# A change to a kernel

A Trainium2 kernel in raw Bass. Each change is traced through the code before it is run; then its result is given, and at the end why.

## The inputs

From the reference program:

~~~python
kernel_name = 'mk_gnn_resnorm_d4_gnn_r32_6ced99'
~~~

The reference program's inputs, by name, type and shape:

~~~text
x: float32 [50000, 128]
src: int32 [25000]
dst: int32 [25000]
edge_type_2: int32 [25000]
edge_type_4: int32 [25000]
L0_gnn_W_rel: float32 [4, 128, 128]
L0_gnn_att_src_rel: float32 [4, 8, 16]
L0_gnn_att_dst_rel: float32 [4, 8, 16]
L0_gnn_bias_rel: float32 [4, 128]
L0_gnn_W_self: float32 [128, 128]
L0_gnn_W_cross: float32 [128, 128]
L0_gnn_att_src_lang: float32 [8, 16]
L0_gnn_att_dst_lang: float32 [8, 16]
L0_gnn_bias_lang: float32 [128]
L1_gnn_W2: float32 [128]
L1_gnn_W3: float32 [128]
L2_gnn_eW1: float32 [3, 2, 256, 64]
L2_gnn_eb1: float32 [3, 2, 64]
L2_gnn_eW2: float32 [3, 2, 64, 32]
L2_gnn_eb2: float32 [3, 2, 32]
L2_gnn_nW1: float32 [3, 192, 64]
L2_gnn_nb1: float32 [3, 64]
L2_gnn_nW2: float32 [3, 64, 128]
L2_gnn_nb2: float32 [3, 128]
L3_gnn_hyperedge_weight: float32 [10000]
L3_gnn_W1: float32 [128, 128]
L3_gnn_b1: float32 [128]
L3_gnn_gamma: float32 [128]
L3_gnn_beta: float32 [128]
L3_gnn_W2: float32 [128, 128]
L3_gnn_b2: float32 [128]
~~~

## The kernel

This version passes the check below. Parts that the changes do not touch are left out, as marked.

~~~python
from contextlib import ExitStack
import numpy as np
import concourse.bass as bass
from concourse import mybir
F32 = mybir.dt.float32
I32 = mybir.dt.int32
BF16 = mybir.dt.bfloat16
ALU = mybir.AluOpType
ACT = mybir.ActivationFunctionType
AX = mybir.AxisListType
P = 128
N = 50000
E = 25000
H5 = 10000
C = 128
# ... lines 16 to 18 left out
U = 4
CH = P * U
NC = -(-E // CH)
EP = NC * CH
NT = EP // P
NP = N // CH
RP, RC = 98, EP // 98
HI = -(-(N + 1) // P)
NOWHERE = 1 << 20
# ... lines 28 to 31 left out
class Phase:
    def __init__(self, nc, name):
        self.nc, self.name, self.stack, self.sems = nc, name, ExitStack(), []
# ... lines 35 to 42 left out
    def sb(self, name, shape, dtype=F32):
        return self.stack.enter_context(self.nc.sbuf_tensor(f"{self.name}_{name}", shape, dtype))
    def ps(self, name, shape=(P, CH)):
        return self.stack.enter_context(self.nc.psum_tensor(f"{self.name}_{name}", list(shape), F32))
    def sem(self, name):
        self.sems.append(self.nc.alloc_semaphore(f"{self.name}_{name}"))
        return self.sems[-1]
# ... lines 50 to 56 left out
def gate(eng, sem, value, passed):
    eng.wait_ge(sem, value)
    eng.sem_inc(passed, 1)
def chunk(flat, i):
    return flat[bass.ds(i * CH, CH)].rearrange("(p u) -> p u", u=U)
def rows(flat, i, parts=P):
    return flat[bass.ds(i * CH, CH)].rearrange("(a e) -> a e", a=1).to_broadcast([parts, CH])
def slot(wide, u):
    return wide[:, u::U]
def gather(pool, tile, table, index, u, done):
    pool.indirect_dma_start(out=tile[:, u, :], out_offset=None, in_=table,
                            in_offset=bass.IndirectOffsetOnAxis(ap=index[:, u:u + 1], axis=0)).then_inc(done, 16)
def scatter(pool, table, tile, index, u, done, last_row):
# ... lines 70 to 76 stand in the diff
            return [ph.sb(f"{name}{k}", shape, dtype) for k in both]
        rec = ph.sb("rec", [P, NT, 4], I32)
        keyi, digit = two("keyi", [P, NT], I32), two("digit", [P, NT], I32)
        key, hi, lo = two("key", [P, NT]), two("hi", [P, NT]), two("lo", [P, NT])
# ... lines 81 to 84 left out
        ident = ph.sb("ident", [P, P])
        ident_b = ph.sb("ident_b", [P, P], BF16)
        ones = ph.sb("ones", [P, HI])
        lob, hib = two("lob", [P, U, P], BF16), two("hib", [P, U, HI], BF16)
        loT = two("loT", [P, CH])
        same = [ph.sb(f"same{j}", [P, CH]) for j in range(U)]
# ... lines 91 to 96 stand in the diff
        ps_place = [ph.ps(f"ps_place{k}") for k in both]
        ps_look = [[ph.ps(f"ps_look{k}{q}") for q in range(2)] for k in both]
        ps_loT = [ph.stack.enter_context(nc.psum_tensor(f"sort_ps_loT{k}", [P, 2 * CH], BF16)) for k in both]
        s = {x: ph.sem(x) for x in ("loaded", "ones", "sentinel", "sent_out", "passed", "digits")}
# ... lines 101 to 105 left out
        def _(sp):
            sp.dma_start(rec[:], records.rearrange("(t p) f -> p t f", p=P)).then_inc(s["loaded"], 16)
            sp.dma_start(iota[:], const["iota"][:, 0:HI]).then_inc(s["loaded"], 16)
            sp.dma_start(tri[:], const["tri"]).then_inc(s["loaded"], 16)
# ... lines 110 to 119 stand in the diff
                        sp.wait_ge(s[f"rank{k}"], g)
                    sp.dma_start(keys_of[k][:], rows(const["dst_src"][k], g)).then_inc(s[f"keys_of{k}"], 16)
            steps(sp, NC, position)
        @block.vector
        def _(dve):
# ... lines 125 to 128 left out
            dve.tensor_copy(ident_b[:], ident[:]).then_inc(s["ones"], 1)
# ... lines 130 to 166 left out
            def position(g, first):
# ... lines 168 to 171 left out
                for k in both:
# ... lines 173 to 175 left out
                    for j in range(U):
# ... lines 177 to 191 left out
                        dve.tensor_tensor_reduce(hit[j][:], ps_look[k][j % 2][:, 0:HI], hib[k][:, j, :], 1.0, 0.0,
                                                 ALU.mult, ALU.add, looked[k][:, j:j + 1]).then_inc(s[f"looked{k}"], 1)
# ... lines 194 to 204 stand in the diff
        def _(pe):
            pe.wait_ge(s["loaded"], 16 * 5)
# ... lines 207 to 254 left out
            steps(act, NC, position)
# ... lines 256 to 290 stand in the diff
            sp.wait_ge(s["ready"], 1)
            for n in names + fl:
                sp.dma_start(flat[n].rearrange("(p k) -> p k", p=RP), f[n][:]).then_inc(s["stored"], 16)
# ... lines 294 to 335 stand in the diff
            sp.dma_start(flat["ones"].rearrange("(p k) -> p k", p=P), ones_row[:]).then_inc(s["out"], 16)
            sp.wait_ge(s["out"], 16)
            for j in range(7):
# ... lines 339 to 363 stand in the diff
                    dve.wait_ge(s["summed"], j)
# ... lines 365 to 372 stand in the diff
            dve.tensor_scalar(b["gap"][:], b["pos"][:], -1.0, 1.0, ALU.mult, ALU.add)
            dve.tensor_tensor(b["safe"][:], b["weight"][:], b["pos"][:], ALU.mult).then_inc(s["step"], 1)
# ... lines 375 to 381 stand in the diff
            dve.tensor_tensor(b["inv_w"][:], b["safe"][:], b["pos"][:], ALU.mult).then_inc(s["ready"], 1)
class Norm:
    def __init__(self, ph, name, eps, tiles=1):
        self.stats = ph.sb(f"{name}_stats", [P, tiles * U, 6])
        self.mv = ph.sb(f"{name}_mv", [P, tiles * U, 2])
        self.root = ph.sb(f"{name}_root", [P, tiles * U])
        self.rstd = ph.sb(f"{name}_rstd", [P, tiles * U])
        self.eps = eps
        self.s_stats, self.s_mv, self.s_root, self.s_rstd, self.s_passed = (
            ph.sem(f"{name}_{x}") for x in ("stats", "mv", "root", "rstd", "passed"))
    def statistics(self, dve, srcs, i):
        for k, src in enumerate(srcs):
# ... lines 394 to 409 left out
    def normalize(self, dve, out, src, done, k=0):
# ... lines 411 to 420 left out
        ident = ph.sb("ident", [P, P])
# ... lines 422 to 432 left out
        x, u, x1, x2, u3, x3, u4, x4 = (tiles(n, [P, U, C]) for n in ("x", "u", "x1", "x2", "u3", "x3", "u4", "x4"))
# ... lines 434 to 436 left out
        hid = tiles("hid", [65, CH])
# ... lines 438 to 463 left out
        loads = [(ident[:], w["ident"]), (wself[:], w["W_self"]), (b1[:], w["nb1"]), (b2c[:], w["nb2"]),
                 (bias[:], w["bias_lang"].rearrange("(a b c) -> a b c", a=1, b=1).to_broadcast([P, U, C])),
                 (b2[:], w["b2"].rearrange("(a b c) -> a b c", a=1, b=1).to_broadcast([P, U, C]))]
# ... lines 467 to 475 left out
                def load(g, k):
                    if not first:
                        sp.wait_ge(s["xT_ps"], g - W + 1)
                    sp.dma_start(x[k][:], at(w["x"], g)).then_inc(s_x[k], 16)
# ... lines 480 to 610 left out
            dve.tensor_tensor(wplus[:], wself[:], ident[:], ALU.add).then_inc(s["ready"], 1)
# ... lines 612 to 622 left out
                def residual(g, k):
                    dve.wait_ge(s["h_ps2"], g + 1)
                    dve.tensor_tensor(u3[k][:], wide(ps_a[k]), x2[k][:], ALU.add).then_inc(s["u3"], 1)
                def add_b2(g, k):
                    dve.wait_ge(s["x3"], g + 1)
                    dve.tensor_tensor(u4[k][:], x3[k][:], b2[:], ALU.add).then_inc(s["u4"], 1)
# ... lines 629 to 656 left out
class Stream:
    def __init__(self, ph, name, table, index, ps, after=None):
        self.table, self.flat, self.ps = table, index, ps
        self.index = ph.sb(f"{name}_index", [P, U], I32)
        self.tile = ph.sb(f"{name}_tile", [P, U, C])
        self.s_index, self.s_rows, self.s_turned, self.s_T = (
            ph.sem(f"{name}_{x}") for x in ("index", "rows", "turned", "T"))
        self.T = ph.sb(f"{name}_T", [P, CH])
    def load_index(self, sp, i, first):
        if not first:
            sp.wait_ge(self.s_turned, i)
        sp.dma_start(self.index[:], chunk(self.flat, i)).then_inc(self.s_index, 16)
    def fetch(self, pool, i, first, s_passed):
        if not first:
            gate(pool, self.s_turned, i, s_passed)
        gate(pool, self.s_index, 16 * (i + 1), s_passed)
        for u in range(U):
            gather(pool, self.tile, self.table, self.index, u, self.s_rows)
    def turn(self, pe, i, first, ident, busy=None):
        pe.wait_ge(self.s_rows, 16 * U * (i + 1))
        if busy is not None:
            pe.wait_ge(*busy)
        for u in range(U):
            ins = pe.transpose(slot(self.ps, u), self.tile[:, u, :], ident[:])
        ins.then_inc(self.s_turned, 1)
    def copy_out(self, act, i, first, free=None):
        act.wait_ge(self.s_turned, i + 1)
        if free is not None:
# ... lines 685 to 692 stand in the diff
    def load_index(self, sp, i, first):
# ... lines 694 to 699 stand in the diff
        for u in range(U):
            scatter(pool, self.table, self.tile, self.index, u, self.s_put, self.last_row)
# ... lines 702 to 719 stand in the diff
            st.fetch(pool, i, first, s_passed)
        if more:
            more(i, first)
    for i in range(ahead):
        fetch(i, i == 0)
    with pool.Fori(ahead, NC) as i:
        fetch(i, False)
        for put in puts:
            put.put(pool, i - ahead, s_passed)
    for i in range(NC - ahead, NC):
        for put in puts:
# ... lines 731 to 739 stand in the diff
        eps = ph.sb("eps", [P, 1])
        run = ph.sb("run", [P, CH])
        prod = ph.sb("prod", [P, CH])
        msg = ph.sb("msg", [P, CH])
        agg = ph.sb("agg", [P, CH])
# ... lines 745 to 753 stand in the diff
        block = ph.block()
# ... lines 755 to 778 stand in the diff
                if not first:
                    pe.wait_ge(put.s_made, i)
# ... lines 781 to 784 left out
        @block.scalar
# ... lines 786 to 792 stand in the diff
        def _(dve):
            dve.memset(eps[:], EPS)
# ... lines 795 to 807 stand in the diff
                dve.wait_ge(s["att"], i + 1)
                if not first:
                    dve.wait_ge(s["carry"], i)
# ... lines 811 to 817 stand in the diff
                if not first:
                    dve.wait_ge(s["out"], i)
                dve.tensor_tensor(both[:], agg[:], dst.T[:], ALU.add).then_inc(s["both"], 1)
                dve.wait_ge(s["out"], i + 1)
                norm.statistics(dve, [ps_out[:].rearrange("p (u c) -> p u c", u=U)], i)
                norm.inverse(dve, i)
# ... lines 824 to 833 stand in the diff
        eb2 = ph.sb("eb2", [64, 1])
        n1m = ph.sb("n1m", [64, 64])
        n1h = ph.sb("n1h", [P, 64])
# ... lines 837 to 843 stand in the diff
        msg = ph.sb("msg", [64, CH])
        agg = ph.sb("agg", [64, CH])
        carry = ph.sb("carry", [64, 1])
        mean = ph.sb("mean", [64, CH])
        hid = ph.sb("hid", [65, CH])
# ... lines 849 to 872 stand in the diff
        late = [(e2[0:64, 0:32], w["eW2"][l, 0]), (e2[64:128, 32:64], w["eW2"][l, 1])]
        if last:
# ... lines 875 to 877 left out
        def _(sp):
            for d, f in loads:
                sp.dma_start(d, f).then_inc(s["weights"], 16)
            sp.wait_ge(s["ready"], 1)
            for d, f in late:
# ... lines 883 to 931 stand in the diff
                pe.matmul(ps_z[:], e1[0][:], src.T[:], start=True, stop=False)
                pe.wait_ge(dst.s_T, i + 1)
# ... lines 934 to 942 left out
                pe.matmul(ps_hid[0:64, :], n1m[:], mean[:], start=False, stop=True).then_inc(s["hid_ps"], 1)
                pe.wait_ge(s["hid"], i + 1)
# ... lines 945 to 958 stand in the diff
                act.activation(z[:], ps_z[:], ACT.Relu, bias=eb1[:, 0:1]).then_inc(s["z"], 1)
                act.wait_ge(s["hid_ps"], i + 1)
# ... lines 961 to 972 left out
        def _(dve):
            dve.memset(e2[:], 0.0)
            dve.memset(eps[:], EPS)
            dve.memset(hid[64:65, :], 1.0)
            dve.memset(carry[:], 0.0).then_inc(s["ready"], 1)
# ... lines 978 to 985 stand in the diff
                if not first:
                    dve.wait_ge(s["carry"], i)
                dve.tensor_tensor_scan(agg[:], run[:], msg[:], carry[:, 0:1], ALU.mult, ALU.add).then_inc(s["agg"], 1)
                dve.wait_ge(s["agg"], i + 1)
                dve.tensor_copy(carry[:], agg[:, CH - 1:CH]).then_inc(s["carry"], 1)
                if not first:
                    dve.wait_ge(s["hid_ps"], i)
# ... lines 993 to 1003 stand in the diff
                    put.free(dve, i, first)
# ... lines 1005 to 1008 left out
                    dve.tensor_tensor(u4[:], put.tile[:], b2[:], ALU.add).then_inc(s["u4"], 1)
# ... lines 1010 to 1015 left out
def hyper_edges(nc, name, source, w_name, target, w, flat, affine=None):
    with Phase(nc, name) as ph:
        ident = ph.sb("ident", [P, P])
        wt = ph.sb("wt", [P, C])
        ac = ph.sb("ac", [P, 2])
        run = ph.sb("run", [P, CH])
        inv = ph.sb("inv", [P, CH])
        agg = ph.sb("agg", [P, CH])
        carry = ph.sb("carry", [P, 1])
        mean = ph.sb("mean", [P, CH])
        zero = ph.sb("zero", [1, C])
        ps_src, ps_out = ph.ps("ps_src"), ph.ps("ps_out")
        src = Stream(ph, "src", source, flat["src_d"], ps_src)
        put = Put(ph, "put", target, flat["put_d"], H5 - 1)
        s = {n: ph.sem(n) for n in ("weights", "ready", "masks", "agg", "carry", "mean", "aff", "out", "passed",
                                    "zeroed")}
# ... lines 1032 to 1050 left out
            pool_steps(pool, (src,), (put,), s["passed"])
# ... lines 1052 to 1086 left out
                dve.tensor_tensor_scan(agg[:], run[:], ps_src[:], carry[:, 0:1], ALU.mult, ALU.add).then_inc(s["agg"], 1)
                dve.wait_ge(s["agg"], i + 1)
                dve.tensor_copy(carry[:], agg[:, CH - 1:CH]).then_inc(s["carry"], 1)
# ... lines 1090 to 1096 left out
        ident = ph.sb("ident", [P, P])
        run = ph.sb("run", [P, CH])
        inv = ph.sb("inv", [P, CH])
        agg = ph.sb("agg", [P, CH])
        carry = ph.sb("carry", [P, 1])
        g = ph.sb("g", [P, CH])
        ps_src, ps_out = ph.ps("ps_src"), ph.ps("ps_out")
        src = Stream(ph, "src", source, flat["dst_s"], ps_src)
        put = Put(ph, "put", tab["out"] if final else target, flat["put_s"], N - 1)
        s = {n: ph.sem(n) for n in ("weights", "ready", "masks", "agg", "carry", "g", "out", "passed",
                                    "gl", "bn", "step", "affine", "stats")}
# ... lines 1108 to 1113 left out
            u4 = ph.sb("u4", [P, U, C])
# ... lines 1115 to 1117 left out
            last = ph.sb("last", [P, CH])
# ... lines 1119 to 1150 left out
            pool_steps(pool, (src, res) if final else (src,), (put,), s["passed"])
# ... lines 1152 to 1188 left out
                dve.tensor_tensor_scan(agg[:], run[:], ps_src[:], carry[:, 0:1], ALU.mult, ALU.add).then_inc(s["agg"], 1)
                dve.wait_ge(s["agg"], i + 1)
                dve.tensor_copy(carry[:], agg[:, CH - 1:CH]).then_inc(s["carry"], 1)
# ... lines 1192 to 1235 left out
def fold_attention(nc, w, att):
    with Phase(nc, "fold") as ph:
# ... lines 1238 to 1243 left out
        ps = ph.ps("ps")
        s = {n: ph.sem(n) for n in ("weights", "blocks", "ps", "done")}
# ... lines 1246 to 1260 left out
        def _(pe):
            pe.wait_ge(s["blocks"], 1)
            at = 0
# ... lines 1264 to 1266 left out
            for m, q in ((wct, 2 * R), (wst, 2 * R), (wst, 2 * R + 1)):
# ... lines 1268 to 1274 stand in the diff
        ident = ph.sb("ident", [P, P])
# ... lines 1276 to 1292 left out
        has, hneg = ([ph.sb(f"{n}{b}", [P, U, RH]) for b in range(2)] for n in ("has", "hneg"))
        dmax, rdT = (ph.sb(n, [P, U, RH]) for n in ("dmax", "rdT"))
        y = [ph.sb(f"y{b}", [P, CH]) for b in range(2)]
        py = ph.sb("py", [P, CH])
# ... lines 1297 to 1309 left out
        hw = ph.sb("hw", [P, NC, U])
# ... lines 1311 to 1317 stand in the diff
                 "mx", "lg5", "lge", "sm", "rs", "alpha", "mixed", "outc", "x_ps", "x_copy", "outb", "u0", "passed",
# ... lines 1319 to 1323 left out
        loads = [(ident[:], w["ident"]), (wrel[:], w["W_rel"]), (wcross[:], w["W_cross"]), (wself[:], w["W_self"]),
# ... lines 1325 to 1366 left out
            pool_steps(pool, (src, dst), (put,), s["passed"], weights, AHEAD)
# ... lines 1368 to 1713 left out
def graph_layers(nc, w, out):
    def dram(name, shape, dtype=F32):
        return nc.dram_tensor(name, shape, dtype).ap()
    tab = {n: dram(f"t_{n}", [N, C]) for n in ("x1", "x2", "h1", "h2", "x3")}
    tab |= {"x": w["x"], "out": out}
# ... lines 1719 to 1739 stand in the diff
    nodes_of_edges(nc, "l3d", edge_tab[1], None, w, tab, flat, affine)
def layouts(i):
    a = np.ascontiguousarray
    dst_src = np.stack([i["dst"], i["src"]]).astype(np.int32)
    records = np.stack([i["dst"], i["src"], i["edge_type_4"], i["edge_type_2"]], axis=1).astype(np.int32)
# ... lines 1745 to 1749 left out
    return {
# ... lines 1751 to 1754 left out
        "iota": np.tile(np.arange(CH, dtype=np.float32), (P, 1)),
# ... lines 1756 to 1761 stand in the diff
        "W_rel": a(i["L0_gnn_W_rel"].transpose(1, 0, 2)),
# ... lines 1763 to 1799 left out
    return run(nc, [arrays], core_ids=[0]).results[0]["out"]
~~~

## The check

Each version is built for the chip and then run in the instruction-level simulator with its race detector on. The run must end, and the outputs must be finite and agree with the reference within bounds. A version can fail by a data race, a semaphore race, a deadlock, NaN or inf, wrong values, a read of memory that it has not written, or a refusal by the build. The simulator fills memory that was never written with NaN and refuses most reads of bytes that still belong to an earlier tile.

## Change 1, to the kernel above

~~~diff
--- before.py
+++ after.py
@@ -70,7 +70,7 @@
     pool.indirect_dma_start(out=table, out_offset=bass.IndirectOffsetOnAxis(ap=index[:, u:u + 1], axis=0),
                             in_=tile[:, u, :], in_offset=None, bounds_check=last_row,
                             oob_is_err=False).then_inc(done, 16)
-def sort_edges(nc, records, const, by_dst, by_src):
+def sort_edges(nc, records, const, by_dst, by_src, from_last):
     both = range(2)
     with Phase(nc, "sort") as ph:
         def two(name, shape, dtype=F32):
@@ -91,6 +91,7 @@
         hit = [ph.sb(f"hit{j}", [P, HI]) for j in range(U)]
         rank, looked, posf = two("rank", [P, U]), two("looked", [P, U]), two("posf", [P, U])
         pos, recst = two("pos", [P, U], I32), two("recst", [P, U, 4], I32)
+        pos_last = ph.sb("pos_last", [P, U], I32)
         place = two("place", [P, HI])
         total, ends = two("total", [P, HI]), two("ends", [P, HI])
         sent = ph.sb("sent", [1, 4], I32)
@@ -110,10 +111,10 @@
             sp.dma_start(low[:, CH - P:CH], const["tri_low"]).then_inc(s["loaded"], 16)
             sp.dma_start(ident[:], const["ident"]).then_inc(s["loaded"], 16)
             sp.wait_ge(s["sentinel"], 1)
-            for ordered in (by_dst, by_src):
+            for ordered in (by_dst, by_src, from_last):
                 sp.dma_start(ordered[0:1, :], sent[:]).then_inc(s["sent_out"], 16)
                 sp.dma_start(ordered[EP + 1:EP + 2, :], sent[:]).then_inc(s["sent_out"], 16)
-            sp.wait_ge(s["sent_out"], 64)
+            sp.wait_ge(s["sent_out"], 96)
             def position(g, first):
                 for k in both:
                     if not first:
@@ -194,11 +195,13 @@
                     dve.wait_ge(s[f"looked{k}"], (g + 1) * U)
                     dve.wait_ge(s[f"rank{k}"], g + 1)
                     if not first:
-                        dve.wait_ge(s[f"scattered{k}"], 16 * U * g)
+                        dve.wait_ge(s[f"scattered{k}"], 16 * U * (2 - k) * g)
                     dve.scalar_tensor_tensor(out=posf[k][:], in0=looked[k][:], scalar=1.0, in1=rank[k][:],
                                              op0=ALU.add, op1=ALU.add).then_inc(s[f"posf{k}"], 1)
                     dve.tensor_copy(recst[k][:], rec[:, bass.ds(g * U, U), :])
                     dve.wait_ge(s[f"posf{k}"], g + 1)
+                    if k == 0:
+                        dve.tensor_scalar(pos_last[:], posf[k][:], -1.0, float(EP + 1), ALU.mult, ALU.add)
                     dve.tensor_copy(pos[k][:], posf[k][:]).then_inc(s[f"pos{k}"], 1)
             steps(dve, NC, position)
         @block.tensor
@@ -256,35 +259,34 @@
         @block.gpsimd
         def _(pool):
             def position(g, first):
-                for k, ordered in enumerate((by_dst, by_src)):
+                for k, targets in enumerate((((by_dst, pos[0]), (from_last, pos_last)), ((by_src, pos[1]),))):
                     gate(pool, s[f"pos{k}"], g + 1, s["passed"])
-                    for j in range(U):
-                        pool.indirect_dma_start(out=ordered, out_offset=bass.IndirectOffsetOnAxis(ap=pos[k][:, j:j + 1], axis=0),
-                                                in_=recst[k][:, j, :], in_offset=None).then_inc(s[f"scattered{k}"], 16)
+                    for ordered, at in targets:
+                        for j in range(U):
+                            pool.indirect_dma_start(
+                                out=ordered, out_offset=bass.IndirectOffsetOnAxis(ap=at[:, j:j + 1], axis=0),
+                                in_=recst[k][:, j, :], in_offset=None).then_inc(s[f"scattered{k}"], 16)
             steps(pool, NC, position)
             for k in both:
-                pool.wait_ge(s[f"scattered{k}"], 16 * NT)
-def derive_orders(nc, by_dst, by_src, flat):
+                pool.wait_ge(s[f"scattered{k}"], 16 * NT * (2 - k))
+def derive_orders(nc, tables, flat):
     with Phase(nc, "orders") as ph:
         s = {x: ph.sem(x) for x in ("loaded", "step", "ready", "stored")}
-        cur, prev, nxt, f = {}, {}, {}, {}
-        for o in "ds":
-            cur[o] = ph.sb(f"cur_{o}", [RP, RC, 4], I32)
-            prev[o] = ph.sb(f"prev_{o}", [RP, RC, 4], I32)
-            nxt[o] = ph.sb(f"next_{o}", [RP, RC, 4], I32)
-        names = ["src_d", "dst_d", "put_d", "src_s", "dst_s", "put_s"]
+        f, goes_on = {}, {}
+        cur, prev, nxt = ({o: ph.sb(f"{name}_{o}", [RP, RC, 4], I32) for o in "drs"} for name in ("cur", "prev", "next"))
+        names = ["src_d", "dst_d", "put_d", "src_r", "put_r", "src_s", "dst_s", "put_s"]
         for n in names:
             f[n] = ph.sb(n, [RP, RC], I32)
-        fl = ["run_d", "run_s", "last_s", "rel_d", "kind0_d", "kind1_d", "reset_d"]
+        fl = ["run_d", "run_r", "run_s", "last_s", "rel_d", "kind0_d", "kind1_d", "kind0_r", "kind1_r", "reset_d"]
         for n in fl:
             f[n] = ph.sb(n, [RP, RC])
-        goes_on = ph.sb("goes_on", [RP, RC])
-        goes_on2 = ph.sb("goes_on2", [RP, RC])
+        for o in "drs":
+            goes_on[o] = ph.sb(f"goes_on_{o}", [RP, RC])
         real = ph.sb("real", [RP, RC])
         block = ph.block()
         @block.sync
         def _(sp):
-            for o, rec in (("d", by_dst), ("s", by_src)):
+            for o, rec in tables.items():
                 for where, at in ((prev, 0), (cur, 1), (nxt, 2)):
                     sp.dma_start(where[o][:], rec[at:at + EP, :].rearrange("(p k) f -> p k f", p=RP)
                                  ).then_inc(s["loaded"], 16)
@@ -294,42 +296,39 @@
             sp.wait_ge(s["stored"], 16 * len(names + fl))
         @block.vector
         def _(dve):
-            dve.wait_ge(s["loaded"], 16 * 6)
-            for o, k, other in (("d", 0, 1), ("s", 1, 0)):
+            dve.wait_ge(s["loaded"], 16 * 9)
+            for o in "drs":
+                k = 1 if o == "s" else 0
                 key = cur[o][:, :, k]
-                own = "dst_d" if o == "d" else "src_s"
-                far = "src_d" if o == "d" else "dst_s"
                 dve.tensor_tensor(f[f"run_{o}"][:], key, prev[o][:, :, k], ALU.is_equal)
-                g = goes_on if o == "d" else goes_on2
-                dve.tensor_tensor(g[:], key, nxt[o][:, :, k], ALU.is_equal)
-                dve.tensor_scalar(f[own][:], key, float(N - 1), None, ALU.min)
-                dve.tensor_scalar(f[far][:], cur[o][:, :, other], float(N - 1 if o == "d" else H5 - 1), None,
-                                  ALU.min).then_inc(s["step"], 1)
-            dve.wait_ge(s["step"], 2)
+                dve.tensor_tensor(goes_on[o][:], key, nxt[o][:, :, k], ALU.is_equal)
+                dve.tensor_scalar(f[f"src_{o}"][:], cur[o][:, :, 1], float(N - 1), None, ALU.min)
+                if o != "r":
+                    dve.tensor_scalar(f[f"dst_{o}"][:], cur[o][:, :, 0], float(N - 1 if o == "d" else H5 - 1), None, ALU.min)
+                if o != "s":
+                    dve.tensor_scalar(f[f"kind0_{o}"][:], cur[o][:, :, 3], 0.0, None, ALU.is_equal)
+                    dve.tensor_scalar(f[f"kind1_{o}"][:], cur[o][:, :, 3], 1.0, None, ALU.is_equal)
+            dve.tensor_scalar(real[:], cur["s"][:, :, 1], float(N), None, ALU.is_lt)
+            dve.tensor_copy(f["rel_d"][:], cur["d"][:, :, 2]).then_inc(s["step"], 1)
+            dve.wait_ge(s["step"], 1)
             dve.tensor_scalar(f["reset_d"][:], f["run_d"][:], -1.0, MASKED, ALU.add, ALU.mult)
-            dve.scalar_tensor_tensor(out=f["put_d"][:], in0=goes_on[:], scalar=float(NOWHERE),
-                                     in1=cur["d"][:, :, 0], op0=ALU.mult, op1=ALU.add)
-            dve.scalar_tensor_tensor(out=f["put_s"][:], in0=goes_on2[:], scalar=float(NOWHERE),
-                                     in1=cur["s"][:, :, 1], op0=ALU.mult, op1=ALU.add)
-            dve.tensor_scalar(real[:], cur["s"][:, :, 1], float(N), None, ALU.is_lt)
-            dve.tensor_scalar(f["kind0_d"][:], cur["d"][:, :, 3], 0.0, None, ALU.is_equal)
-            dve.tensor_scalar(f["kind1_d"][:], cur["d"][:, :, 3], 1.0, None, ALU.is_equal)
-            dve.tensor_copy(f["rel_d"][:], cur["d"][:, :, 2]).then_inc(s["step"], 1)
-            dve.wait_ge(s["step"], 3)
-            dve.tensor_tensor(f["last_s"][:], real[:], goes_on2[:], ALU.is_gt).then_inc(s["ready"], 1)
+            for o in "drs":
+                dve.scalar_tensor_tensor(out=f[f"put_{o}"][:], in0=goes_on[o][:], scalar=float(NOWHERE),
+                                         in1=cur[o][:, :, 1 if o == "s" else 0], op0=ALU.mult, op1=ALU.add)
+            dve.tensor_tensor(f["last_s"][:], real[:], goes_on["s"][:], ALU.is_gt).then_inc(s["ready"], 1)
 def count_runs(nc, flat, sums):
     SC = EP // 7
     with Phase(nc, "runs") as ph:
         s = {x: ph.sem(x) for x in ("ones", "loaded", "summed", "stored", "back", "step", "ready", "out")}
-        run = [ph.sb(f"run{j}", [4, SC]) for j in range(2)]
-        val = [ph.sb(f"val{j}", [4, SC]) for j in range(2)]
-        out = [ph.sb(f"out{j}", [4, SC]) for j in range(2)]
-        b = {n: ph.sb(n, [RP, RC]) for n in ("inv0", "inv1", "inv_deg", "weight", "pos", "safe", "inv", "inv_w",
-                                             "gap", "t0", "t1", "t2")}
+        run = [ph.sb(f"run{j}", [6, SC]) for j in range(2)]
+        val = [ph.sb(f"val{j}", [6, SC]) for j in range(2)]
+        out = [ph.sb(f"out{j}", [6, SC]) for j in range(2)]
+        b = {n: ph.sb(n, [RP, RC]) for n in ("inv0", "inv1", "inv_deg", "weight", "back0", "back1", "pos", "safe",
+                                             "inv", "inv_w", "gap", "t0", "t1", "t2", "t3", "t4")}
         ones_row = ph.sb("ones_row", [P, EP // P])
         block = ph.block()
-        vals = ["kind0_d", "kind1_d", "ones", "weight_s"]
-        facs = ["inv0_d", "inv1_d", "inv_deg_d", "inv_w_s"]
+        vals = ["kind0_d", "kind1_d", "ones", "weight_s", "kind0_r", "kind1_r"]
+        facs = ["inv0_d", "inv1_d", "inv_deg_d", "inv_w_s", "inv0_r", "inv1_r"]
         @block.sync
         def _(sp):
             sp.wait_ge(s["ones"], 1)
@@ -339,25 +338,25 @@
                 if j >= 2:
                     sp.wait_ge(s["summed"], j - 1)
                 at = slice(j * SC, (j + 1) * SC)
-                for q in range(4):
-                    order = "run_s" if q == 3 else "run_d"
+                for q in range(6):
+                    order = "run_s" if q == 3 else "run_r" if q > 3 else "run_d"
                     sp.dma_start(run[j % 2][q:q + 1, :], flat[order][at].rearrange("(a e) -> a e", a=1)).then_inc(s["loaded"], 16)
                     sp.dma_start(val[j % 2][q:q + 1, :], flat[vals[q]][at].rearrange("(a e) -> a e", a=1)).then_inc(s["loaded"], 16)
-                sp.wait_ge(s["loaded"], 128 * (j + 1))
+                sp.wait_ge(s["loaded"], 192 * (j + 1))
                 sp.wait_ge(s["summed"], j + 1)
                 sp.dma_start(sums[:, at], out[j % 2][:]).then_inc(s["stored"], 16)
                 sp.wait_ge(s["stored"], 16 * (j + 1))
-            for q, n in enumerate(("inv0", "inv1", "inv_deg", "weight")):
+            for q, n in enumerate(("inv0", "inv1", "inv_deg", "weight", "back0", "back1")):
                 sp.dma_start(b[n][:], sums[q].rearrange("(p k) -> p k", p=RP)).then_inc(s["back"], 16)
             sp.wait_ge(s["ready"], 1)
-            for n, q in zip(facs, ("t0", "t1", "t2", "inv_w")):
+            for n, q in zip(facs, ("t0", "t1", "t2", "inv_w", "t3", "t4")):
                 sp.dma_start(flat[n].rearrange("(p k) -> p k", p=RP), b[q][:]).then_inc(s["out"], 16)
-            sp.wait_ge(s["out"], 16 * 5)
+            sp.wait_ge(s["out"], 16 * 7)
         @block.vector
         def _(dve):
             dve.memset(ones_row[:], 1.0).then_inc(s["ones"], 1)
             for j in range(7):
-                dve.wait_ge(s["loaded"], 128 * (j + 1))
+                dve.wait_ge(s["loaded"], 192 * (j + 1))
                 if j >= 2:
                     dve.wait_ge(s["stored"], 16 * (j - 1))
                 if j >= 1:
@@ -365,8 +364,8 @@
                 dve.tensor_tensor_scan(out[j % 2][:], run[j % 2][:], val[j % 2][:],
                                        0.0 if j == 0 else out[1 - j % 2][:, SC - 1:SC], ALU.mult, ALU.add
                                        ).then_inc(s["summed"], 1)
-            dve.wait_ge(s["back"], 64)
-            for n in ("inv0", "inv1", "inv_deg"):
+            dve.wait_ge(s["back"], 96)
+            for n in ("inv0", "inv1", "inv_deg", "back0", "back1"):
                 dve.tensor_scalar(b[n][:], b[n][:], 1.0, None, ALU.max)
             dve.tensor_scalar(b["pos"][:], b["weight"][:], 0.0, None, ALU.is_gt).then_inc(s["step"], 1)
             dve.wait_ge(s["step"], 1)
@@ -375,7 +374,7 @@
             dve.wait_ge(s["step"], 2)
             dve.tensor_tensor(b["inv"][:], b["safe"][:], b["gap"][:], ALU.add).then_inc(s["step"], 1)
             dve.wait_ge(s["step"], 3)
-            for n, q in (("inv0", "t0"), ("inv1", "t1"), ("inv_deg", "t2")):
+            for n, q in (("inv0", "t0"), ("inv1", "t1"), ("inv_deg", "t2"), ("back0", "t3"), ("back1", "t4")):
                 dve.reciprocal(b[q][:], b[n][:])
             dve.reciprocal(b["safe"][:], b["inv"][:]).then_inc(s["step"], 1)
             dve.wait_ge(s["step"], 4)
@@ -685,8 +684,10 @@
             act.wait_ge(*free)
         act.copy(self.T[:], self.ps[:]).then_inc(self.s_T, 1)
 class Put:
-    def __init__(self, ph, name, table, index, last_row):
-        self.table, self.flat, self.last_row = table, index, last_row
+    def __init__(self, ph, name, table, index, last_row, by_edge=None):
+        self.table, self.flat, self.last_row, self.by_edge = table, index, last_row, by_edge
+        if by_edge is not None:
+            self.s_kept = ph.sem(f"{name}_kept")
         self.index = ph.sb(f"{name}_index", [P, U], I32)
         self.tile = ph.sb(f"{name}_tile", [P, U, C])
         self.s_index, self.s_made, self.s_put = (ph.sem(f"{name}_{x}") for x in ("index", "made", "put"))
@@ -694,6 +695,11 @@
         if not first:
             sp.wait_ge(self.s_put, 16 * U * i)
         sp.dma_start(self.index[:], chunk(self.flat, i)).then_inc(self.s_index, 16)
+    def keep(self, sp, i):
+        if self.by_edge is not None:
+            sp.wait_ge(self.s_made, i + 1)
+            sp.dma_start(self.by_edge[bass.ds(i * CH, CH), :].rearrange("(p u) c -> p u c", u=U), self.tile[:]
+                         ).then_inc(self.s_kept, 16)
     def put(self, pool, i, s_passed):
         gate(pool, self.s_made, i + 1, s_passed)
         gate(pool, self.s_index, 16 * (i + 1), s_passed)
@@ -702,18 +708,59 @@
     def free(self, eng, i, first):
         if not first:
             eng.wait_ge(self.s_put, 16 * U * i)
+            if self.by_edge is not None:
+                eng.wait_ge(self.s_kept, 16 * i)
+class Held:
+    def __init__(self, ph, name, by_edge, ps):
+        self.by_edge, self.ps = by_edge, ps
+        self.tile = ph.sb(f"{name}_tile", [P, U, C])
+        self.fresh = ph.sb(f"{name}_fresh", [P, CH])
+        self.carry = ph.sb(f"{name}_carry", [P, 1])
+        self.T = ph.sb(f"{name}_T", [P, CH])
+        self.s_rows, self.s_turned, self.s_fresh, self.s_T, self.s_carry = (
+            ph.sem(f"{name}_{x}") for x in ("rows", "turned", "fresh", "T", "carry"))
+    def load(self, sp, i, first):
+        if not first:
+            sp.wait_ge(self.s_turned, i)
+        at = bass.ds((NC - 1) * CH - i * CH, CH)
+        sp.dma_start(self.tile[:], self.by_edge[at, :].rearrange("(p u) c -> p u c", u=U)).then_inc(self.s_rows, 16)
+    def turn(self, pe, i, first, flip):
+        pe.wait_ge(self.s_rows, 16 * (i + 1))
+        if not first:
+            pe.wait_ge(self.s_fresh, i)
+        for u in range(U):
+            ins = pe.matmul(slot(self.ps, u), self.tile[:, U - 1 - u, :], flip[:], start=True, stop=True)
+        ins.then_inc(self.s_turned, 1)
+    def hold(self, dve, i, first, run, free=None):
+        dve.wait_ge(self.s_turned, i + 1)
+        dve.scalar_tensor_tensor(out=self.fresh[:], in0=run[:], scalar=-1.0, in1=self.ps[:], op0=ALU.add, op1=ALU.mult
+                                 ).then_inc(self.s_fresh, 1)
+        dve.wait_ge(self.s_fresh, i + 1)
+        if free is not None:
+            dve.wait_ge(*free)
+        if not first:
+            dve.wait_ge(self.s_carry, i)
+        dve.tensor_tensor_scan(self.T[:], run[:], self.fresh[:], 0.0 if first else self.carry[:, 0:1], ALU.mult,
+                               ALU.subtract).then_inc(self.s_T, 1)
+        dve.wait_ge(self.s_T, i + 1)
+        dve.tensor_copy(self.carry[:], self.T[:, CH - 1:CH]).then_inc(self.s_carry, 1)
 def sp_steps(sp, body, puts, ahead=1):
+    def scattered(i, first):
+        for p in puts:
+            p.load_index(sp, i, first)
+        for p in puts:
+            p.keep(sp, i)
     for i in range(ahead + 1):
         body(i, i == 0)
-    for p in puts:
-        p.load_index(sp, 0, True)
+    scattered(0, True)
     with sp.Fori(ahead + 1, NC) as i:
         body(i, False)
-        for p in puts:
-            p.load_index(sp, i - ahead, False)
+        scattered(i - ahead, False)
     for i in range(NC - ahead, NC):
-        for p in puts:
-            p.load_index(sp, i, False)
+        scattered(i, False)
+    for p in puts:
+        if p.by_edge is not None:
+            sp.wait_ge(p.s_kept, 16 * NC)
 def pool_steps(pool, streams, puts, s_passed, more=None, ahead=1):
     def fetch(i, first):
         for st in streams:
@@ -731,9 +778,10 @@
             put.put(pool, i, s_passed)
     for put in puts:
         pool.wait_ge(put.s_put, 16 * U * NC)
-def edge_attention(nc, w, tab, flat):
+def edge_attention(nc, w, tab, flat, kept):
     with Phase(nc, "l1") as ph:
         ident = ph.sb("ident", [P, P])
+        flip = ph.sb("flip", [P, P])
         w23 = ph.sb("w23", [P, 2])
         w3b = ph.sb("w3b", [P, P])
         ones = ph.sb("ones", [P, P])
@@ -745,9 +793,9 @@
         carry = ph.sb("carry", [P, 1])
         both = ph.sb("both", [P, CH])
         ps_src, ps_dst, ps_att, ps_out = (ph.ps(n) for n in ("ps_src", "ps_dst", "ps_att", "ps_out"))
-        src = Stream(ph, "src", tab["x1"], flat["src_d"], ps_src)
-        dst = Stream(ph, "dst", tab["x1"], flat["dst_d"], ps_dst)
-        put = Put(ph, "x2", tab["x2"], flat["put_d"], N - 1)
+        src = Stream(ph, "src", tab["x1"], flat["src_r"], ps_src)
+        dst = Held(ph, "dst", kept["x1"], ps_dst)
+        put = Put(ph, "x2", tab["x2"], flat["put_r"], N - 1, kept["x2"])
         norm = Norm(ph, "norm", eps)
         s = {n: ph.sem(n) for n in ("weights", "ready", "run", "prod", "att", "msg", "agg", "carry", "both", "out",
                                     "passed")}
@@ -755,24 +803,25 @@
         @block.sync
         def _(sp):
             sp.dma_start(ident[:], w["ident"]).then_inc(s["weights"], 16)
+            sp.dma_start(flip[:], w["flip"]).then_inc(s["weights"], 16)
             sp.dma_start(w23[:], w["l1_w23"]).then_inc(s["weights"], 16)
             def body(i, first):
                 src.load_index(sp, i, first)
-                dst.load_index(sp, i, first)
+                dst.load(sp, i, first)
                 if not first:
                     sp.wait_ge(s["agg"], i)
-                sp.dma_start(run[:], rows(flat["run_d"], i)).then_inc(s["run"], 16)
+                sp.dma_start(run[:], rows(flat["run_r"], i)).then_inc(s["run"], 16)
             sp_steps(sp, body, (put,))
         @block.gpsimd
         def _(pool):
-            pool_steps(pool, (src, dst), (put,), s["passed"])
+            pool_steps(pool, (src,), (put,), s["passed"])
         @block.tensor
         def _(pe):
-            pe.wait_ge(s["weights"], 32)
+            pe.wait_ge(s["weights"], 48)
             pe.wait_ge(s["ready"], 3)
             def body(i, first):
                 src.turn(pe, i, first, ident, None if first else (src.s_T, i))
-                dst.turn(pe, i, first, ident, None if first else (dst.s_T, i))
+                dst.turn(pe, i, first, flip)
                 pe.wait_ge(s["prod"], i + 1)
                 pe.matmul(ps_att[:], w3b[:], prod[:], start=True, stop=True).then_inc(s["att"], 1)
                 pe.wait_ge(s["both"], i + 1)
@@ -786,7 +835,6 @@
         def _(act):
             def body(i, first):
                 src.copy_out(act, i, first, None if first else (s["msg"], i))
-                dst.copy_out(act, i, first, None if first else (s["both"], i))
                 norm.rootof(act, i)
             steps(act, NC, body)
         @block.vector
@@ -795,13 +843,14 @@
             dve.memset(carry[:], 0.0)
             dve.memset(ones[:], 1.0).then_inc(s["ready"], 1)
             dve.wait_ge(s["ready"], 1)
-            dve.wait_ge(s["weights"], 32)
+            dve.wait_ge(s["weights"], 48)
             dve.tensor_scalar(w3b[:], ones[:], w23[:, 1:2], None, ALU.mult).then_inc(s["ready"], 1)
             dve.wait_ge(s["ready"], 2)
             dve.sem_inc(s["ready"], 1)
             def body(i, first):
+                dve.wait_ge(s["run"], 16 * (i + 1))
+                dst.hold(dve, i, first, run, None if first else (s["both"], i))
                 dve.wait_ge(src.s_T, i + 1)
-                dve.wait_ge(dst.s_T, i + 1)
                 if not first:
                     dve.wait_ge(s["att"], i)
                 dve.tensor_tensor(prod[:], src.T[:], dst.T[:], ALU.mult).then_inc(s["prod"], 1)
@@ -811,7 +860,6 @@
                 dve.scalar_tensor_tensor(out=msg[:], in0=src.T[:], scalar=w23[:, 0:1], in1=ps_att[:],
                                          op0=ALU.mult, op1=ALU.mult).then_inc(s["msg"], 1)
                 dve.wait_ge(s["msg"], i + 1)
-                dve.wait_ge(s["run"], 16 * (i + 1))
                 dve.tensor_tensor_scan(agg[:], run[:], msg[:], carry[:, 0:1], ALU.mult, ALU.add).then_inc(s["agg"], 1)
                 dve.wait_ge(s["agg"], i + 1)
                 dve.tensor_copy(carry[:], agg[:, CH - 1:CH]).then_inc(s["carry"], 1)
@@ -824,10 +872,12 @@
                 put.free(dve, i, first)
                 norm.normalize(dve, put.tile, ps_out[:].rearrange("p (u c) -> p u c", u=U), put.s_made)
             steps(dve, NC, body)
-def edge_perceptrons(nc, l, w, tab, flat):
+def edge_perceptrons(nc, l, w, tab, flat, kept):
     last = l == 2
+    o = "drd"[l]
     with Phase(nc, f"l2_{l}") as ph:
         ident = ph.sb("ident", [P, P])
+        flip = ph.sb("flip", [P, P])
         e1 = [ph.sb(f"e1_{x}", [P, C]) for x in ("src", "dst")]
         e2 = ph.sb("e2", [P, 64])
         eb1 = ph.sb("eb1", [P, 1])
@@ -837,7 +887,7 @@
         nb1 = ph.sb("nb1", [64, 1])
         n2 = ph.sb("n2", [65, C])
         eps = ph.sb("eps", [P, 1])
-        run = ph.sb("run", [64, CH])
+        run = ph.sb("run", [P, CH])
         kind = ph.sb("kind", [64, CH])
         inv = ph.sb("inv", [64, CH])
         z = ph.sb("z", [P, CH])
@@ -849,24 +899,23 @@
         ps_src, ps_dst, ps_z, ps_m, ps_hid, ps_out = (
             ph.ps(n) for n in ("ps_src", "ps_dst", "ps_z", "ps_m", "ps_hid", "ps_out"))
         table = tab[("x2", "h1", "h2")[l]]
-        src = Stream(ph, "src", table, flat["src_d"], ps_src)
-        dst = Stream(ph, "dst", table, flat["dst_d"], ps_dst)
-        put = Put(ph, "put", tab[("h1", "h2", "x3")[l]], flat["put_d"], N - 1)
+        src = Stream(ph, "src", table, flat[f"src_{o}"], ps_src)
+        dst = Held(ph, "dst", kept[("x2", "h1", "h2")[l]], ps_dst)
+        put = Put(ph, "put", tab[("h1", "h2", "x3")[l]], flat[f"put_{o}"], N - 1, kept.get(("h1", "h2", "x3")[l]))
         puts = [put]
         s = {n: ph.sem(n) for n in ("weights", "ready", "masks", "z_ps", "z", "m_ps", "msg", "agg", "carry", "mean",
                                     "hid_ps", "hid", "out", "passed", "pe_passed")}
         if last:
             b2 = ph.sb("b2", [P, U, C])
-            res = ph.sb("res_tile", [P, U, C])
-            res_index = ph.sb("res_index", [P, U], I32)
+            res = Held(ph, "res", kept["x2"], ph.ps("ps_res"))
             u3 = ph.sb("u3", [P, U, C])
             u4 = ph.sb("u4", [P, U, C])
-            s |= {n: ph.sem(n) for n in ("res_index", "res", "u3", "u4")}
+            s |= {n: ph.sem(n) for n in ("u3", "u4")}
             norm3, norm4 = Norm(ph, "norm3", eps), Norm(ph, "norm4", eps)
             put4 = Put(ph, "put4", tab["out"], flat["put_d"], N - 1)
             puts.append(put4)
         block = ph.block()
-        loads = [(ident[:], w["ident"]), (e1[0][:], w["eW1"][l, 0]), (e1[1][:], w["eW1"][l, 1]),
+        loads = [(ident[:], w["ident"]), (flip[:], w["flip"]), (e1[0][:], w["eW1"][l, 0]), (e1[1][:], w["eW1"][l, 1]),
                  (eb1[:], w["eb1"][l]), (eb2[:], w["eb2"][l]), (n1m[:], w["nW1"][l, 0:64, :]),
                  (n1h[:], w["nW1"][l, 64:192, :]), (nb1[:], w["nb1_cols"][l]), (n2[0:64, :], w["nW2"][l]),
                  (n2[64:65, :], w["nb2_rows"][l:l + 1, :])]
@@ -883,49 +932,28 @@
                 sp.dma_start(d, f).then_inc(s["weights"], 16)
             def body(i, first):
                 src.load_index(sp, i, first)
-                dst.load_index(sp, i, first)
+                dst.load(sp, i, first)
                 if not first:
                     sp.wait_ge(s["mean"], i)
-                sp.dma_start(run[:], rows(flat["run_d"], i, 64)).then_inc(s["masks"], 16)
+                sp.dma_start(run[:], rows(flat[f"run_{o}"], i)).then_inc(s["masks"], 16)
                 for q in range(2):
-                    sp.dma_start(kind[32 * q:32 * q + 32, :], rows(flat[f"kind{q}_d"], i, 32)).then_inc(s["masks"], 16)
-                    sp.dma_start(inv[32 * q:32 * q + 32, :], rows(flat[f"inv{q}_d"], i, 32)).then_inc(s["masks"], 16)
+                    sp.dma_start(kind[32 * q:32 * q + 32, :], rows(flat[f"kind{q}_{o}"], i, 32)).then_inc(s["masks"], 16)
+                    sp.dma_start(inv[32 * q:32 * q + 32, :], rows(flat[f"inv{q}_{o}"], i, 32)).then_inc(s["masks"], 16)
                 if last:
-                    if not first:
-                        sp.wait_ge(s["u3"], i)
-                    sp.dma_start(res_index[:], chunk(flat["dst_d"], i)).then_inc(s["res_index"], 16)
+                    res.load(sp, i, first)
             sp_steps(sp, body, puts)
         @block.gpsimd
         def _(pool):
-            if not last:
-                pool_steps(pool, (src, dst), puts, s["passed"])
-                return
-            def residual(i, first):
-                if not first:
-                    gate(pool, s["u3"], i, s["passed"])
-                gate(pool, s["res_index"], 16 * (i + 1), s["passed"])
-                for u in range(U):
-                    gather(pool, res, tab["x2"], res_index, u, s["res"])
-            src.fetch(pool, 0, True, s["passed"])
-            dst.fetch(pool, 0, True, s["passed"])
-            residual(0, True)
-            with pool.Fori(1, NC) as i:
-                src.fetch(pool, i, False, s["passed"])
-                dst.fetch(pool, i, False, s["passed"])
-                for p in puts:
-                    p.put(pool, i - 1, s["passed"])
-                residual(i, False)
-            for p in puts:
-                p.put(pool, NC - 1, s["passed"])
-            for p in puts:
-                pool.wait_ge(p.s_put, 16 * U * NC)
+            pool_steps(pool, (src,), puts, s["passed"])
         @block.tensor
         def _(pe):
             pe.wait_ge(s["weights"], NW)
             pe.wait_ge(s["ready"], 1)
             def body(i, first):
                 src.turn(pe, i, first, ident, None if first else (src.s_T, i))
-                dst.turn(pe, i, first, ident, None if first else (dst.s_T, i))
+                dst.turn(pe, i, first, flip)
+                if last:
+                    res.turn(pe, i, first, flip)
                 pe.wait_ge(src.s_T, i + 1)
                 if not first:
                     pe.wait_ge(s["z"], i)
@@ -945,14 +973,17 @@
                 if not first:
                     pe.wait_ge(s["u3"] if last else put.s_made, i)
                 for u in range(U):
-                    ins = pe.matmul(ps_out[:, u * C:(u + 1) * C], slot(hid, u), n2[:], start=True, stop=True)
+                    ins = pe.matmul(ps_out[:, u * C:(u + 1) * C], slot(hid, u), n2[:], start=True, stop=not last)
+                    if last:
+                        if u == 0:
+                            pe.wait_ge(res.s_T, i + 1)
+                        ins = pe.matmul(ps_out[:, u * C:(u + 1) * C], slot(res.T, u), ident[:], start=False, stop=True)
                 ins.then_inc(s["out"], 1)
             steps(pe, NC, body)
         @block.scalar
         def _(act):
             def body(i, first):
                 src.copy_out(act, i, first, None if first else (s["z_ps"], i))
-                dst.copy_out(act, i, first, None if first else (s["hid_ps"], i))
                 act.wait_ge(s["z_ps"], i + 1)
                 if not first:
                     act.wait_ge(s["m_ps"], i)
@@ -978,8 +1009,11 @@
             dve.wait_ge(s["weights"], NW)
             dve.wait_ge(s["ready"], 1)
             def body(i, first):
+                dve.wait_ge(s["masks"], 80 * (i + 1))
+                dst.hold(dve, i, first, run, None if first else (s["hid_ps"], i))
+                if last:
+                    res.hold(dve, i, first, run, None if first else (s["out"], i))
                 dve.wait_ge(s["m_ps"], i + 1)
-                dve.wait_ge(s["masks"], 80 * (i + 1))
                 dve.scalar_tensor_tensor(out=msg[:], in0=ps_m[0:64, :], scalar=eb2[:, 0:1], in1=kind[:],
                                          op0=ALU.add, op1=ALU.mult).then_inc(s["msg"], 1)
                 dve.wait_ge(s["msg"], i + 1)
@@ -993,11 +1027,9 @@
                 dve.tensor_tensor(mean[:], agg[:], inv[:], ALU.mult).then_inc(s["mean"], 1)
                 if last:
                     dve.wait_ge(s["out"], i + 1)
-                    dve.wait_ge(s["res"], 16 * U * (i + 1))
                     if not first:
                         dve.wait_ge(put.s_made, i)
-                    dve.tensor_tensor(u3[:], ps_out[:].rearrange("p (u c) -> p u c", u=U), res[:], ALU.add
-                                      ).then_inc(s["u3"], 1)
+                    dve.tensor_copy(u3[:], ps_out[:].rearrange("p (u c) -> p u c", u=U)).then_inc(s["u3"], 1)
                     dve.wait_ge(s["u3"], i + 1)
                     norm3.statistics(dve, [u3], i)
                     norm3.inverse(dve, i)
@@ -1268,7 +1300,7 @@
                 ins = pe.matmul(ps[:, at:at + H], m[:], blocks[:, q, :], start=True, stop=True)
                 at += H
             ins.then_inc(s["ps"], 1)
-def relational_attention(nc, w, tab, flat, att):
+def relational_attention(nc, w, tab, flat, att, kept):
     RH = R * H
     K = R + 1
     with Phase(nc, "l0") as ph:
@@ -1311,7 +1343,7 @@
         src = Stream(ph, "src", tab["x"], flat["src_d"], ps_x)
         dst = Stream(ph, "dst", tab["x"], flat["dst_d"], ps_x)
         T = {n: [st.T, ph.sb(f"{n}_T1", [P, CH])] for n, st in (("src", src), ("dst", dst))}
-        put = Put(ph, "put", tab["x1"], flat["put_d"], N - 1)
+        put = Put(ph, "put", tab["x1"], flat["put_d"], N - 1, kept["x1"])
         norm = Norm(ph, "norm", eps)
         names = ["weights", "ready", "spread3", "masks", "logit", "logit_copy", "cap", "lk", "lm", "m", "mshift", "d1", "e", "c",
                  "p", "den", "dcarry", "denT_ps", "dmax", "rdT", "rd_ps", "ld", "lg0", "lg1", "lg2", "lg3", "lg4",
@@ -1719,21 +1751,24 @@
     edge_tab = [tab["x1"][0:H5, :], tab["x2"][0:H5, :]]
     node_sums = tab["h1"]
     by_dst, by_src = dram("by_dst", [EP + 2, 4], I32), dram("by_src", [EP + 2, 4], I32)
-    flat = {n: dram(f"f_{n}", [EP], I32) for n in ("src_d", "dst_d", "put_d", "src_s", "dst_s", "put_s")}
-    flat |= {n: dram(f"f_{n}", [EP]) for n in ("run_d", "run_s", "last_s", "rel_d", "kind0_d", "kind1_d", "reset_d", "ones",
-                                               "weight_s", "inv0_d", "inv1_d", "inv_deg_d", "inv_w_s")}
-    sums = dram("sums", [4, EP])
+    flat = {n: dram(f"f_{n}", [EP], I32) for n in ("src_d", "dst_d", "put_d", "src_r", "put_r", "src_s", "dst_s", "put_s")}
+    flat |= {n: dram(f"f_{n}", [EP]) for n in ("run_d", "run_r", "run_s", "last_s", "rel_d", "kind0_d", "kind1_d",
+                                               "kind0_r", "kind1_r", "reset_d", "ones",
+                                               "weight_s", "inv0_r", "inv1_r", "inv0_d", "inv1_d", "inv_deg_d", "inv_w_s")}
+    from_last = dram("from_last", [EP + 2, 4], I32)
+    kept = {n: dram(f"kept_{n}", [EP, C]) for n in ("x1", "x2", "h1", "h2")}
+    sums = dram("sums", [6, EP])
     affine = dram("affine", [P, 2])
-    sort_edges(nc, w["records"], w, by_dst, by_src)
-    derive_orders(nc, by_dst, by_src, flat)
+    sort_edges(nc, w["records"], w, by_dst, by_src, from_last)
+    derive_orders(nc, {"d": by_dst, "r": from_last, "s": by_src}, flat)
     dense_pass(nc, w, tab)
     with nc.sbuf_tensor("att", [P, 11 * H], F32) as att:
         fold_attention(nc, w, att)
-        relational_attention(nc, w, tab, flat, att)
+        relational_attention(nc, w, tab, flat, att, kept)
     count_runs(nc, flat, sums)
-    edge_attention(nc, w, tab, flat)
+    edge_attention(nc, w, tab, flat, kept)
     for l in range(3):
-        edge_perceptrons(nc, l, w, tab, flat)
+        edge_perceptrons(nc, l, w, tab, flat, kept)
     hyper_edges(nc, "l3a", tab["x3"], "W1_T", edge_tab[0], w, flat)
     nodes_of_edges(nc, "l3b", edge_tab[0], node_sums, w, tab, flat, affine)
     hyper_edges(nc, "l3c", node_sums, "W2_T", edge_tab[1], w, flat, affine)
@@ -1756,6 +1791,7 @@
         "tri": np.triu(np.ones((P, P), np.float32), 1),
         "tri_low": np.tril(np.ones((P, P), np.float32), -1),
         "ident": np.eye(P, dtype=np.float32),
+        "flip": a(np.eye(P, dtype=np.float32)[::-1]),
         "heads": heads,
         "spread": spread.reshape(R * H, R, C),
         "rid": (np.arange(R * H) // H).astype(np.float32).reshape(R * H, 1),
~~~

### Trace

1. The hunks in order.
- `sort_edges`: third table `from_last`, tile `pos_last` [128,4] I32, `sent_out` 64→96, `scattered0` threshold doubled.
- The sort's Pool block: two scatters for k=0, one for k=1, and the final wait.
- `derive_orders`: orders d, r, s; 9 loads; 18 stored arrays; one `step`.
- `count_runs`: 4→6 rows, `loaded` 192 per trip, `back` 96, `out` 112.
- `Put`: `by_edge`, `s_kept`, `keep`, a longer `free`. New class `Held`. `sp_steps` calls `keep`.
- `edge_attention`: `dst` becomes `Held`, orders become r, `flip` is loaded, the `run` wait moves up.
- `edge_perceptrons`: order `"drd"[l]`, `dst` and `res` are `Held`, `run` [64,CH]→[P,CH], residual added in `ps_out`.
- `relational_attention`: `put` keeps x1.
- `graph_layers` and the inputs: DRAM tensors and `flip`.

2. Sort. Does `pos_last` get overwritten under a scatter? Each trip scatters 2·4 DMAs for k=0, which is 128 on `scattered0`. DVE waits `16 * U * (2 - k) * g`: 128 at g=1, 6144 at g=48. The final Pool wait is 16·196·2 = 6272 = 49·128. For k=1 it stays 64 per trip. `pos_last` is written after the `posf0` wait and ahead of the copy that increments `pos0`; VectorE is strict FIFO, and the gate on `pos0` follows. With EP=25088, `-posf + 25089` maps 1..25088 onto 25088..1, so sentinel rows 0 and 25089 stay apart. Six sentinel DMAs give 96. Those counts agree.

3. `derive_orders`. Nine loads give 144, which is the wait. `src_d`, `dst_d`, `src_s`, `dst_s` keep their old columns and clamps. `run_r`, `goes_on["r"]`, `kind0_r`, `kind1_r` precede the increment on `rel_d`; the reader of `goes_on["r"]` waits `step` 1, and SP's stores of the others wait `ready` 1. All 18 names exist in `flat`, and `dst_r` is never requested. The new bytes per partition are small: three more 4096-byte tiles and a few 1024-byte ones.

4. `count_runs`. Twelve DMAs per trip: 192, 384, ..., 1344 at j=6. `sums` is [6, EP]. Six loads back give 96. `out` takes the ones row plus six factors, 112 = 16·7. `back0` and `back1` are clamped, then inverted to `t3`, `t4`. `inv0_r` is a running count, complete at the last edge of a reversed run, which is where `put_r` scatters.

5. Is the reversal right? Row e of the d order becomes row EP-1-e of the r order. `Held.load` for i=0 reads rows 24576..25087; i=24 reads 12288 on; i=48 reads 0..511. Output column 4p'+u must be element 511-(4p'+u), which sits at tile row 127-p', lane 3-u. The matmul of `self.tile[:, U - 1 - u, :]` with `flip` gives exactly that. `flip` is loaded in both phases, with `weights` 48 in l1; `NW` is on lines left out. Four `start=True` matmuls share a bank, but each is complete by itself and `first_mm` clears bits, not data.

6. Does `hold` broadcast the correct value? `fresh = (run-1)*ps` is -ps at a run start and 0 inside. The scan gives `run*state - fresh`: ps at the start, the state afterwards. The first edge of a reversed run is the last edge of the earlier order, hence the finished value. The orders alternate: x1 in d, x2 in r, h1 in d, h2 in r; layer 2 runs d and reads h2 and x2, both r.

7. Reuse inside `Held`. `tile` is reloaded after `s_turned` i; `ps` is rewritten after `s_fresh` i; `T` is rewritten after `both`, `hid_ps` or `out` at i; `carry` is guarded by `s_T` and `s_carry`. In l1 `run` is reloaded after `agg` i, the last of its three reads. These are ordered.

8. Can `keep` block SP for ever? `keep(0)` waits `s_made` 1 after body(0) and body(1). Chunk 0 needs only body(0). Chunk 1 through `free` needs `s_put` 64 and `s_kept` 16, both from chunk 0, already issued. In the middle, SP issues body(j) after chunk j-1-ahead is made; Pool fetches chunk j under the same condition. The final wait is 16·49 = 784. No cycle appears. The l0 callers of `free` are left out.

9. Residual in `ps_out`. For each u, `start=True` with `hid`, then `start=False` with `res.T`, before the next u starts; a later clear cannot reach an unfinished group. `u == 0` waits `res.s_T`, which DVE gives before its `m_ps` wait. Banks: six plus `ps_res` is seven of eight.

10. The widened `run` in `edge_perceptrons`. The declaration becomes `run = ph.sb("run", [P, CH])`, because `hold` multiplies it with 128-partition `ps` tiles: matched there. The load `rows(flat[f"run_{o}"], i)` fills 128 partitions. Who else reads `run`? The scan, which lies between the hunks that begin at old lines 978 (eight lines) and 993, so it is untouched: `dve.tensor_tensor_scan(agg[:], run[:], msg[:], carry[:, 0:1], ALU.mult, ALU.add)`.

11. Its operands are now: `agg` [64, 512], `run` [128, 512], `msg` [64, 512], `carry` [64, 1]. Is `run` sliced to 64 there? The line says `run[:]`, the whole tile. The Trainium skill's page on SBUF says that an instruction carries a single `num_active_channels` count, so in this scan an operand of 128 partitions beside an output of 64 cannot be expressed. `edge_attention`'s similar scan has 128 on all sides; the other edit sites do not touch this one. It is issued for l = 0, 1, 2, at the first trip, while the instruction is being constructed.

12. Weighing. Counts, reversal, hold, slots and banks close. The one open fault is the scan with mismatched partition counts, independent of schedule and met before anything runs. The forecast is that the build refuses the kernel on this operand shape; the remaining doubt is whether the builder compares the shapes of a scan's inputs, since a count taken from the output alone would read just the first 64 identical rows and be harmless.

Verdict before the run: the build refuses it (chance of passing: 17 in 100).

### Result

The version was refused by the build.

~~~text
AssertionError: tensor_tensor_scan partition size mismatch: AP[0] has 64 partitions, AP[1] has 128 partitions
  line 1003, in edge_perceptrons: @block.vector
  line 1047, in _: steps(dve, NC, body)
  line 53, in steps: body(0, True)
  line 1022, in body: dve.tensor_tensor_scan(agg[:], run[:], msg[:], carry[:, 0:1], ALU.mult, ALU.add).then_inc(s["agg"], 1)
~~~

## Trying a fix

Steps 10 and 11 found this fault. AP[0] with 64 partitions is `agg`, and AP[1] with 128 is `run`, widened for `hold`. The repair must give the scan 64 rows while `hold` keeps all 128; slicing at the scan does both.

~~~diff
--- before.py
+++ after.py
@@ -1020,5 +1020,5 @@
                 if not first:
                     dve.wait_ge(s["carry"], i)
-                dve.tensor_tensor_scan(agg[:], run[:], msg[:], carry[:, 0:1], ALU.mult, ALU.add).then_inc(s["agg"], 1)
+                dve.tensor_tensor_scan(agg[:], run[0:64, :], msg[:], carry[:, 0:1], ALU.mult, ALU.add).then_inc(s["agg"], 1)
                 dve.wait_ge(s["agg"], i + 1)
                 dve.tensor_copy(carry[:], agg[:, CH - 1:CH]).then_inc(s["carry"], 1)
~~~

With `run[0:64, :]` every scan operand has 64 partitions, starting at partition 0, and each row of `run` holds the same broadcast values. No wait or count moves. The remaining risk is what the refusal hid: the seventh PSUM bank of layer 2, the reversed orders, and the left-out callers of `free` and `sp_steps` in l0. The printed waits close, so a pass is more likely than not. Chance of passing: 77 in 100.

The patched version passed the check.

The patched version passed in the simulator and was not run on a chip. The patch cures the fault: every operand of the scan has 64 partitions, `hold` still reads all 128, and no wait is added or part of the change given up. The forecast's risks, the seventh bank, the reversed orders and the left-out callers in l0, passed together in one run, which tests none of them alone.

## Why change 1 failed

The deciding rule is that all tensor operands of one scan must cover the same number of partitions. The build's assertion states it, and the SBUF page of the Trainium skill agrees, since an instruction carries a single `num_active_channels` count. The same scan line stood in the passing kernel, protected by the [64, CH] declaration of `run`. The first 64 partitions of the wider tile hold the same mask, because `rows` broadcasts one row to all of them.

On a chip. The build refuses this version, so no program exists and nothing reaches a chip.

The trace in hindsight. The forecast of a refusal was right, and step 11 decided it. Step 4 is loose in one place: `inv0_r` holds the reciprocal of the clamped running count, not the count. The recounted figures hold: 6272 = 49·128, 144 from nine loads, 1344 at j=6, 112 = 16·7, 784 = 16·49, and seven banks of eight. The result settles step 12's doubt whether the builder compares a scan's inputs: it does. Step 12's aside that reading just the first 64 rows would be harmless fits the patched version, which names those rows and passed. Step 5 left `NW`, and step 8 the l0 callers of `free`, to left-out lines.

To carry over. When a change widens a tile's partition count for a new reader, find every older instruction that still takes the whole tile with `[:]` and compare its partition count with the other operands there, including lines the diff does not touch.
